# A change to a kernel

A Trainium2 kernel in raw Bass. Each change is traced through the code before it is run; then its result is given, and at the end why.

## The kernel

This version passes the check below. Parts that the changes do not touch are left out, as marked.

~~~python
from contextlib import ExitStack
import numpy as np
import concourse.bass as bass
from concourse import mybir
from concourse.alu_op_type import AluOpType as ALU
F32 = mybir.dt.float32
F16 = mybir.dt.float16
BF16 = mybir.dt.bfloat16
I32 = mybir.dt.int32
U16 = mybir.dt.uint16
U8 = mybir.dt.uint8
ACT = mybir.ActivationFunctionType
AX = mybir.AxisListType
P = 128
B, L, D, H = 2, 1024, 512, 16
HD = D // H
F = 4 * D
DT, FT = D // P, F // P
HPT = P // HD
C = 32
TB = 256
TG = B * TB
G = L // TB
NT = TG // P
NCH, CB = TG // C, TB // C
EPS = 1e-5
WS = 1024.0
LEAST = 2.0 ** -28
QB = 32
QW = 1024
EXPONENT = 0x7F800000
MAIN = [("F", 0), ("W", 0), ("F", 1), ("F", 2), ("F", 3), ("A", 0), ("U", 0), ("F", 4), ("A", 1), ("U", 1),
        ("F", 5), ("C", 1), ("X", 0), ("F", 6), ("F", 7), ("A", 2), ("U", 2), ("F", 8), ("F", 9), ("A", 3),
        ("U", 3), ("F", 10), ("S", 0), ("F", 11), ("F", 12), ("F", 13), ("F", 14), ("F", 15), ("F", 16),
        ("Y", 0), ("Y", 1), ("Y", 2), ("Y", 3)]
FFN_ITEMS = ("F", "W")
BANK_TURN = [("Ad", 0), ("Al", 0), ("U", 0), ("Ad", 1), ("Al", 1), ("U", 1), ("Ad", 2), ("Al", 2), ("U", 2),
             ("Ad", 3), ("Al", 3), ("U", 3), ("Y", 0), ("Y", 1), ("Y", 2), ("Y", 3)]
FIRST = 0
DVE_STEPS = 67
def first(g):
    return isinstance(g, int) and g == FIRST
class Tally:
    def __init__(self, sem):
        self.sem, self.base, self.n = sem, 0, 0
    def at(self, base):
        self.base, self.n = base, 0
    def mark(self, instruction):
        self.n += 1
        instruction.then_inc(self.sem, 1)
    def now(self):
        return self.base + self.n
def layer_kernel(nc, x, Wq, Wk, Wv, Wg, Wo, gamma, beta, w_up, b_up, w_dn, b_dn, ident, masks, out):
    with ExitStack() as ctx:
        def sb(name, shape, dt):
            return ctx.enter_context(nc.sbuf_tensor(name, shape, dt))
        def sem(name):
            return ctx.enter_context(nc.semaphore(name))
        wT = sb("wT", [P, 4, 2, DT, D], F16)
        woT = sb("woT", [P, 2, DT, D], F16)
        wup = sb("wup", [P, DT, F], BF16)
        wdn = sb("wdn", [P, FT, D], BF16)
# ... lines 63 to 65 left out
        row = sb("row", [P, D], F32)
        idf = sb("idf", [P, P], F32)
# ... lines 68 to 71 left out
        nat = sb("nat", [P, NT, D], F32)
        hl = sb("hl", [P, NT, 2, D], F16)
# ... lines 74 to 77 left out
        xr = sb("xr", [P, 2, D], F32)
        xnT = sb("xnT", [P, 2, DT, TG], F16)
        xpT = sb("xpT", [P, 2, DT, TG], F16)
        ynT = sb("ynT", [P, 2, DT, TG], F16)
# ... lines 82 to 84 left out
        V = sb("V", [P, DT, TG], F32)
        A = sb("A", [P, DT, NCH, C], F32)
        S = sb("S", [P, DT, B, CB + 1, HD], F32)
        Stmp = sb("Stmp", [P, DT, B, HD], F32)
        suf = sb("suf", [P, 2 * TG], F32)
        Qd = sb("Qd", [P, 2, TG], F32)
# ... lines 91 to 95 left out
        KT = sb("KT", [P, 2, TG], F32)
        hid = sb("hid", [P, 2, TG], F32)
        hh = sb("hh", [P, 2, 2, TG], F16)
        qst = ynT[:, 0, :, :].rearrange("p a b -> p (a b)").bitcast(F32)
        qx = ynT[:, 1, :, :].rearrange("p a b -> p (a b)").bitcast(F32)
        qu = hid[:, :, :].rearrange("p a b -> p (a b)")
        q0 = hh[:, 0, :, :].rearrange("p a b -> p (a b)").bitcast(BF16)
        q1 = hh[:, 1, :, :].rearrange("p a b -> p (a b)").bitcast(BF16)
        q2 = xr[:, 0, :].bitcast(BF16)
        qb = xr[:, 1, :]
        acc = [ctx.enter_context(nc.psum_tensor(f"acc{j}", [P, D], F32)) for j in range(4)]
        two = [ctx.enter_context(nc.psum_tensor(f"two{j}", [P, D], F32)) for j in range(2)]
        gla = [ctx.enter_context(nc.psum_tensor(f"gla{j}", [P, D], F32)) for j in range(2)]
        proj_bank = [two[0], two[1], gla[0], gla[1]]
        x_in = sem("x_in")
        w_in = [sem(f"w_in{m}") for m in range(5)]
        c_in = sem("c_in")
        q_in = sem("q_in")
        res_in = [sem(f"res_in{i}") for i in range(2)]
        out_done = [sem(f"out_done{i}") for i in range(2)]
        xp_copied = sem("xp_copied")
        dve_step = sem("dve_step")
# ... lines 118 to 122 left out
        row_ok = sem("row_ok")
        c_ready = sem("c_ready")
        p_ready = sem("p_ready")
        q_ready = sem("q_ready")
        q_read = sem("q_read")
        ln_stat = sem("ln_stat")
        ln_ve = sem("ln_ve")
        ln_rstd = sem("ln_rstd")
        ln_norm = sem("ln_norm")
        ln_hi = sem("ln_hi")
        ln_lo = sem("ln_lo")
# ... lines 134 to 163 left out
        up_v = w_up.rearrange("(t p) (s n) -> t s p n", p=P, n=QW)
        dn_v = w_dn.rearrange("(s u p) n -> s p u n", p=P, u=QW // D)
        SLICES = [("up", t, s) for t in range(DT) for s in range(F // QW)] + [("dn", 0, s) for s in range(FT * D // QW)]
        def tile_of(dram, g, j):
            return dram[:, j // (NT // B), bass.ds(g, 1), j % (NT // B), :].rearrange("p a d -> p (a d)")
        def ln_index(kind, g):
            if kind == "y":
                return 2 * g + 2
            return 2 * g - 1
        def transposed_index(n):
            return n - 1 if isinstance(n, int) and n == 2 * G else n
        def bank_of(kind, dt):
            return gla[BANK_TURN.index((kind, dt)) % 2]
# ... lines 177 to 183 left out
        def _(sp):
            def load_x(g):
                for b in range(B):
                    sp.dma_start(nat[:, b * 2:b * 2 + 2, :],
                                 x_g[:, b, bass.ds(g, 1), :, :].rearrange("p a j d -> p (a j) d")).then_inc(x_in, 16)
            stages = [pre, k, q, V, A]
            load_x(0)
            sp.dma_start(idf[:], ident).then_inc(c_in, 16)
            sp.dma_start(Q8[:, 0, 0:64], masks).then_inc(c_in, 16)
            sp.dma_start(gam[:], gamma.rearrange("(t p) -> p t", p=P), allow_slow_non_contiguous=True).then_inc(c_in, 16)
            sp.dma_start(bet[:], beta.rearrange("(t p) -> p t", p=P), allow_slow_non_contiguous=True).then_inc(c_in, 16)
            sp.dma_start(bup[:], b_up.rearrange("(t p) -> p t", p=P), allow_slow_non_contiguous=True).then_inc(c_in, 16)
            sp.dma_start(row[:], b_dn.rearrange("(a d) -> a d", a=1).to_broadcast([P, D])).then_inc(c_in, 16)
            for m, w in enumerate((Wg, Wk, Wq, Wv, Wo)):
                dst = stages[m][:] if m < 4 else A[:].rearrange("p a b c -> p a (b c)")
                sp.dma_start(dst, w.rearrange("(t p) n -> p t n", p=P)).then_inc(w_in[m], 16)
            for n, (kind, t, s) in enumerate(SLICES):
                if n:
                    sp.wait_ge(q_read, n)
                src, dst = (up_v[t, s], qst) if kind == "up" else (dn_v[s], qst.rearrange("p (u n) -> p u n", n=D))
                sp.dma_start(dst, src).then_inc(q_in, 16)
                if n == 1:
                    sp.wait_ge(ln_lo, 4)
                    load_x(1)
            sp.wait_ge(hl_out, 4)
            sp.dma_start(xpT[:], xnT[:]).then_inc(xp_copied, 16)
            def outputs(g, more):
                for j in range(NT):
                    sp.wait_ge(comb, 4 * (g - 1) + j + 1)
                    sp.dma_start(tile_of(out_g, g - 1, j), xr[:, j % 2, :]).then_inc(out_done[j % 2], 16)
                    if j < 2:
                        sp.wait_ge(out_done[j], 32 * (g - 1) + 16)
                        sp.dma_start(xr[:, j, :], tile_of(x_g, g - 1, j + 2)).then_inc(res_in[j], 16)
                for j in range(2):
                    sp.wait_ge(out_done[j], 32 * g)
                    if more:
                        sp.dma_start(xr[:, j, :], tile_of(x_g, g, j)).then_inc(res_in[j], 16)
            sp.wait_ge(q_ready, len(SLICES))
            for j in range(2):
                sp.dma_start(xr[:, j, :], tile_of(x_g, 0, j)).then_inc(res_in[j], 16)
            with sp.Fori(1, G) as g:
                sp.wait_ge(ln_lo, 4 * (2 * g + 1))
                load_x((g + 1) % G)
                sp.wait_ge(up_mm, 16 * g)
                sp.dma_start(xpT[:], xnT[:]).then_inc(xp_copied, 16)
                outputs(g, True)
            outputs(G, False)
        @block.gpsimd
        def _(pool):
            nc.gpsimd.memset(eps[:], EPS).then_inc(p_ready, 1)
            nc.gpsimd.memset(half[:], -0.5).then_inc(p_ready, 1)
            def layer_norm(n):
                pool.wait_ge(ln_stat, 4 * n + 4)
                nc.gpsimd.tensor_tensor(ve[:], mv[:, :, 1], eps[:], ALU.add).then_inc(ln_ve, 1)
                pool.wait_ge(ln_ve, n + 1)
                nc.gpsimd.tensor_tensor(rstd[:], ve[:], half[:], ALU.pow).then_inc(ln_rstd, 1)
                for j in range(NT):
                    pool.wait_ge(ln_hi, 4 * n + j + 1)
                    nc.gpsimd.tensor_tensor(hl[:, j, 1, :], nat[:, j, :], hl[:, j, 0, :], ALU.subtract).then_inc(ln_lo, 1)
            def residual(g, j):
                pool.wait_ge(res_in[j % 2], 32 * (g - 1) + 16 * (j // 2) + 16)
                nc.gpsimd.tensor_tensor(xr[:, j % 2, :], xr[:, j % 2, :], row[:], ALU.add).then_inc(res_ok, 1)
            def main(g, ffn, rec):
                if ffn:
                    layer_norm(ln_index("y", g - 1))
                    for j in range(2):
                        residual(g, j)
                for kind, i in MAIN:
                    if kind == "F" and ffn and i < FT:
                        n = FT * (g - 1) + i
                        pool.wait_ge(h_hi, n + 1)
                        if i >= 2:
                            pool.wait_ge(dn_mm, (FT - 1) * (g - 1) + i - 1)
                        nc.gpsimd.tensor_tensor(hh[:, i % 2, 1, :], hid[:, i % 2, :], hh[:, i % 2, 0, :],
                                                ALU.subtract).then_inc(h_lo, 1)
                    if kind == "X" and rec:
                        layer_norm(ln_index("x", g + 1))
                if ffn:
                    for j in range(2, NT):
                        residual(g, j)
            pool.wait_ge(p_ready, 2)
            layer_norm(0)
            pool.wait_ge(row_ok, 1)
            main(FIRST, False, True)
            with pool.Fori(1, G) as g:
                main(g, True, True)
            main(G, True, False)
        @block.scalar
        def _(act):
            def transposed(n, dst, j):
                act.wait_ge(hl_T, 4 * transposed_index(n) + j + 1)
                src = two[j % 2][:].bitcast(F16).rearrange("p (h t c) -> p h t c", h=2, t=DT)
                nc.scalar.activation(dst[:, :, :, j * P:(j + 1) * P], src, ACT.Copy).then_inc(hl_out, 1)
            def main(g, ffn, rec):
                if rec:
                    if not first(g):
                        act.wait_ge(xp_copied, 16 * g)
                    for j in range(NT):
                        transposed(0 if first(g) else ln_index("x", g), xnT, j)
                    if ffn:
                        act.wait_ge(y_T, 4 * g)
                    for dt in range(DT):
                        n = 16 * g + 4 * dt
                        act.wait_ge(proj, n + 1)
                        nc.scalar.activation(pre[:, dt, :], proj_bank[0][:], ACT.Sigmoid, scale=1.0 / WS).then_inc(proj_out, 1)
                        act.wait_ge(proj, n + 2)
                        nc.scalar.activation(k[:, dt, :], proj_bank[1][:], ACT.Copy, scale=1.0 / WS).then_inc(proj_out, 1)
                        act.wait_ge(proj, n + 3)
                        nc.scalar.activation(q[:, dt, :], proj_bank[2][:], ACT.Copy,
                                             scale=HD ** -0.5 / WS / WS).then_inc(proj_out, 1)
                if ffn:
                    for j in range(NT):
                        transposed(ln_index("y", g - 1), ynT, j)
                for kind, i in MAIN:
                    if kind == "F" and ffn and i < FT:
                        n = FT * (g - 1) + i
                        act.wait_ge(up_mm, n + 1)
                        if i >= 2:
                            act.wait_ge(h_lo, n - 1)
                        nc.scalar.activation(hid[:, i % 2, :], two[i % 2][:], ACT.Gelu_apprx_tanh,
                                             bias=bup[:, i:i + 1]).then_inc(h_f, 1)
                        act.wait_ge(h_f, n + 1)
                        if i >= 2:
                            act.wait_ge(dn_mm, (FT - 1) * (g - 1) + i - 1)
                        nc.scalar.activation(hh[:, i % 2, 0, :], hid[:, i % 2, :], ACT.Copy).then_inc(h_hi, 1)
                    if kind == "U" and rec:
                        act.wait_ge(u_mm, 4 * g + i + 1)
                        if ffn and i == 0:
                            act.wait_ge(carry, g)
                        nc.scalar.activation(S[:, i, :, 1:, :],
                                             bank_of("U", i)[:].rearrange("p (b c v) -> p b c v", b=B, c=CB),
                                             ACT.Copy).then_inc(u_out, 1)
                    if kind == "Y" and rec:
                        act.wait_ge(y_mm, 4 * g + i + 1)
                        nc.scalar.activation(pre[:, i, :], bank_of("Y", i)[:], ACT.Copy).then_inc(y_out, 1)
            act.wait_ge(c_ready, 1)
            for m in range(5):
                for t in range(DT):
                    n = DT * m + t
                    act.wait_ge(w_T, n + 1)
                    bank = proj_bank[n % 4]
                    if m == 4:
                        if t >= 2:
                            act.wait_ge(row_mm, t - 1)
                        nc.scalar.activation(Kd[:, :, :].rearrange("p a b -> p (a b)")[:, (t % 2) * D:(t % 2 + 1) * D],
                                             bank[:], ACT.Copy).then_inc(wo_copy, 1)
                        nc.scalar.activation(woT[:, 0, t, :], bank[:], ACT.Identity,
                                             scale=gam[:, t:t + 1]).then_inc(w_hi, 1)
                    else:
                        nc.scalar.activation(wT[:, m, 0, t, :], bank[:], ACT.Copy, scale=WS).then_inc(w_hi, 1)
            main(FIRST, False, True)
            with act.Fori(1, G) as g:
                main(g, True, True)
            main(G, True, False)
        @block.vector
        def _(dve):
            chain = Tally(dve_step)
            def link(instruction):
                chain.mark(instruction)
                dve.wait_ge(dve_step, chain.now())
# ... lines 344 to 357 left out
            def v_transposed(g, dt):
                dve.wait_ge(proj, 16 * g + 4 * dt + 4)
                nc.vector.transpose(V[:, dt, :], proj_bank[3][:]).then_inc(v_out, 1)
            def of(t, hf):
                return t[:, 2 * hf:2 * hf + 2, :].rearrange("p a b -> p (a b)")
# ... lines 363 to 371 left out
            def decays(g, hf):
                dve.wait_ge(proj_out, 12 * g + 6 * hf + 6)
                a = of(pre, hf)
                link(nc.vector.tensor_scalar(a, a, LEAST, None, ALU.max))
                pairs, s2 = blocks(a, 2), blocks(suf[:], 2)
                chain.mark(nc.vector.memset(s2[:, :, 1:2], 1.0))
                link(nc.vector.tensor_copy(s2[:, :, 0:1], pairs[:, :, 1:2]))
                link(nc.vector.tensor_tensor(pairs[:, :, 1:2], pairs[:, :, 1:2], pairs[:, :, 0:1], ALU.mult))
                double(hf, 2)
            def in_block(g, hf):
                if hf:
                    dve.wait_ge(a_d, 4 * g + 2)
                p, s = blocks(of(pre, hf), 8), blocks(suf[:], 8)
                qv, kv = blocks(of(q, hf), 8), blocks(of(k, hf), 8)
                qd, kd = (blocks(t[:].rearrange("p a b -> p (a b)"), 8) for t in (Qd, Kd))
                chain.mark(nc.vector.reciprocal(qd[:, :, 0:4], s[:, :, 0:4]))
                chain.mark(nc.vector.reciprocal(kd[:, :, 4:8], p[:, :, 4:8]))
                chain.mark(nc.vector.tensor_tensor(qd[:, :, 4:8], qv[:, :, 4:8], p[:, :, 4:8], ALU.mult))
                link(nc.vector.tensor_tensor(kd[:, :, 0:4], kv[:, :, 0:4], s[:, :, 0:4], ALU.mult))
                chain.mark(nc.vector.tensor_tensor(qd[:, :, 0:4], qd[:, :, 0:4], qv[:, :, 0:4], ALU.mult))
                nc.vector.tensor_tensor(kd[:, :, 4:8], kd[:, :, 4:8], kv[:, :, 4:8], ALU.mult).then_inc(qk_d, 1)
# ... lines 393 to 409 left out
            def rest_of_chain(g, hf):
                double(hf, 4)
                level(g, hf, 8, Q8, K8)
                double(hf, 8)
                level(g, hf, 16, Q16, K16)
                double(hf, 16)
                whole_chunk(g, hf)
# ... lines 417 to 442 left out
            def combine(g, j):
                dve.wait_ge(acc_ok, 4 * (g - 1) + j + 1)
                dve.wait_ge(res_ok, 4 * (g - 1) + j + 1)
                nc.vector.scalar_tensor_tensor(xr[:, j % 2, :], acc[j][:], 1.0 / WS, xr[:, j % 2, :],
                                               ALU.mult, ALU.add).then_inc(comb, 1)
            def quantise(n):
                kind, t, s = SLICES[n]
                dve.wait_ge(q_in, 16 * (n + 1))
                nb = QW // QB
                blk = qx.rearrange("p (n b) -> p n b", b=QB)
                amax, inv, scl = qb[:, 0:nb], qb[:, nb:2 * nb], qb[:, 2 * nb:3 * nb]
                nc.vector.transpose(qx, qst).then_inc(q_read, 1)
                dve.wait_ge(q_read, n + 1)
                link(nc.vector.tensor_reduce(amax, blk, AX.X, ALU.max, apply_absolute_value=True))
                link(nc.vector.tensor_scalar(amax, amax, 1e-30, None, ALU.max))
                e = amax.bitcast(I32)
                link(nc.vector.tensor_scalar(e, e, EXPONENT, None, ALU.bitwise_and))
                chain.mark(nc.vector.tensor_scalar(inv.bitcast(I32), e, -1.0, float(257 << 23), ALU.mult, ALU.add))
                up = 0 if kind == "up" else 10
                link(nc.vector.tensor_scalar(scl.bitcast(I32), e, float((up - 3) << 23), None, ALU.add))
                link(nc.vector.tensor_tensor(blk, blk, inv.unsqueeze(2).to_broadcast([P, nb, QB]), ALU.mult))
                link(nc.vector.tensor_scalar(qu.bitcast(I32), qx.bitcast(I32), 0x7FFFFFFF, None, ALU.bitwise_and))
                chain.mark(nc.vector.tensor_scalar(q0, qu, 0.5, None, ALU.is_ge))
                link(nc.vector.tensor_scalar(q1, qu, 1.5, None, ALU.is_ge))
                link(nc.vector.tensor_scalar(qu, qu, 2.0, 12.0, ALU.max, ALU.min))
                chain.mark(nc.vector.tensor_tensor(q0, q0, q1, ALU.add))
                high = qu.bitcast(U16).rearrange("p (n two) -> p n two", two=2)[:, :, 1]
                r = q2.bitcast(U16)
                link(nc.vector.tensor_scalar(r, high, 32.0, None, ALU.add))
                link(nc.vector.tensor_scalar(r, r, 0xFFC0, None, ALU.bitwise_and))
                link(nc.vector.tensor_tensor(q0, q0, q2, ALU.add))
                link(nc.vector.scalar_tensor_tensor(q0.rearrange("p (n b) -> p n b", b=QB),
                                                    q0.rearrange("p (n b) -> p n b", b=QB), -2.0,
                                                    scl.unsqueeze(2).to_broadcast([P, nb, QB]), ALU.add, ALU.mult))
                sign = qx.bitcast(U16).rearrange("p (n two) -> p n two", two=2)[:, :, 1]
                link(nc.vector.scalar_tensor_tensor(q0.bitcast(U16), sign, 0x8000, q0.bitcast(U16),
                                                    ALU.bitwise_and, ALU.bitwise_or))
                dst = (wup[:, t, s * QW:(s + 1) * QW] if kind == "up" else
                       wdn[:, s * (QW // D):(s + 1) * (QW // D), :].rearrange("p a b -> p (a b)"))
                nc.vector.transpose(dst, q0).then_inc(q_ready, 1)
                dve.wait_ge(q_ready, n + 1)
            def main(g, ffn, rec, slices=()):
                slices = list(slices)
                def some(n):
                    for _ in range(n):
                        if slices:
                            quantise(slices.pop(0))
                y_src = lambda j: acc[j][:]
                if ffn:
                    n = ln_index("y", g - 1)
                    statistics(n, y_src, y_T, lambda j: 4 * (g - 1) + j + 1)
                    dve.wait_ge(hl_T, 4 * transposed_index(n))
                    normalise(n, y_src)
                if rec:
                    if ffn:
                        nc.vector.tensor_copy(S[:, :, :, 0, :], S[:, :, :, CB, :]).then_inc(carry, 1)
                    v_transposed(g, 0)
                    v_transposed(g, 1)
                    decays(g, 0)
                    v_transposed(g, 2)
                    in_block(g, 0)
                    v_transposed(g, 3)
                    rest_of_chain(g, 0)
                for kind, i in MAIN:
                    if not rec and kind not in FFN_ITEMS:
                        continue
                    if kind == "C":
                        decays(g, 1)
                        in_block(g, 1)
                        rest_of_chain(g, 1)
                        some(1)
                    if kind == "X":
                        n = ln_index("x", g + 1)
                        statistics(n, lambda j: nat[:, j, :], x_in, lambda j: 32 * (g + 2))
                        dve.wait_ge(hl_T, 4 * transposed_index(n))
                        normalise(n, lambda j: nat[:, j, :])
                    if kind == "A":
                        some(1)
                        weights_out(g, i)
                    if kind == "S":
                        some(2)
                        states(g)
                    if kind == "F" and i == FT and ffn:
                        for j in range(NT):
                            combine(g, j)
                some(len(slices))
            dve.wait_ge(c_in, 96)
            chain.mark(nc.vector.tensor_copy(idh[:], idf[:]))
            chain.mark(nc.vector.tensor_copy(msk[:], Q8[:, 0, 0:64]))
            chain.mark(nc.vector.memset(K8[:], 0.0))
            chain.mark(nc.vector.memset(K16[:], 0.0))
# ... lines 534 to 540 left out
            for m in range(5):
                for t in range(DT):
                    dve.wait_ge(w_hi, DT * m + t + 1)
                    bank = proj_bank[(DT * m + t) % 4]
                    dst, hi, s = ((woT[:, 1, t, :], woT[:, 0, t, :], gam[:, t:t + 1]) if m == 4 else
                                  (wT[:, m, 1, t, :], wT[:, m, 0, t, :], WS))
                    nc.vector.scalar_tensor_tensor(dst, bank[:], s, hi, ALU.mult, ALU.subtract).then_inc(w_lo, 1)
            dve.wait_ge(row_mm, DT)
            nc.vector.tensor_tensor(row[:], row[:], acc[0][:], ALU.add).then_inc(row_ok, 1)
            dve.wait_ge(w_T, 5 * DT)
            link(nc.vector.memset(A[:], 0.0))
            main(FIRST, False, True, range(len(SLICES)))
            before = chain.now()
            with dve.Fori(1, G) as g:
                chain.at(before + (g - 1) * DVE_STEPS)
# ... lines 556 to 560 left out
        def _(pe):
# ... lines 562 to 613 left out
            def tiles(dst, lhsT, rhs, start=True, stop=True):
                for i in range(HPT):
                    r = slice(HD * i, HD * (i + 1))
                    last = nc.tensor.matmul(dst[r], lhsT[r], rhs[r], start=start, stop=stop)
                return last
# ... lines 619 to 637 left out
                    last = tiles(bank_of("U", dt)[:, r], KT[:, dt % 2, r], V[:, dt, r])
                last.then_inc(u_mm, 1)
            def outputs(g, dt):
                wait_apart(pe, *turn(g, "Y", dt), (a_l_out, 4 * g + dt + 1), (s_ok, g + 1))
                for c in range(NCH):
                    r = slice(C * c, C * (c + 1))
                    tiles(bank_of("Y", dt)[:, r], V[:, dt, r], A[:, dt, c, :], True, False)
                    last = tiles(bank_of("Y", dt)[:, r], S[:, dt, c // CB, c % CB, :], q[:, dt, r], False, True)
                last.then_inc(y_mm, 1)
            def main(g, ffn, rec):
                if rec:
                    for j in range(NT):
                        halves_T(0 if first(g) else ln_index("x", g), j)
                if ffn:
                    for j in range(NT):
                        pe.wait_ge(y_out, 4 * g)
                        for t in range(DT):
                            last = nc.tensor.transpose(acc[j][:, t * P:(t + 1) * P], pre[:, t, j * P:(j + 1) * P], idf[:])
                        last.then_inc(y_T, 1)
                if rec:
                    pe.wait_ge(hl_out, (4 if first(g) else 4 * ln_index("x", g) + 4))
                    for dt in range(DT):
                        project(g, dt)
                    pe.wait_ge(proj_out, 12 * g + 12)
                    pe.wait_ge(v_out, 4 * g + 4)
                if ffn:
                    n = ln_index("y", g - 1)
                    for j in range(NT):
                        halves_T(n, j)
                for kind, i in MAIN:
                    if kind == "F" and ffn:
                        if i == 0:
                            pe.wait_ge(hl_out, 4 * transposed_index(ln_index("y", g - 1)) + 4)
                            pe.wait_ge(xp_copied, 16 * g)
                            pe.wait_ge(q_ready, len(SLICES))
                        if i < FT:
                            up(g, i)
                        if i:
                            down(g, i - 1)
                    if kind == "W" and ffn:
                        output_projection(g)
                    if kind == "A" and rec:
                        weights(g, i)
                    if kind == "U" and rec:
                        chunk_states(g, i)
                    if kind == "Y" and rec:
                        outputs(g, i)
                if ffn and rec:
                    pe.wait_ge(comb, 4 * g)
            pe.wait_ge(c_in, 96)
            for m in range(5):
                pe.wait_ge(w_in[m], 16)
                stage = (pre, k, q, V, A)[m]
                for t in range(DT):
# ... lines 692 to 695 left out
                    for o in range(DT):
                        src = stage[:, o, t * P:(t + 1) * P] if m < 4 else stage[:, o, :, :].rearrange("p a b -> p (a b)")[:, t * P:(t + 1) * P]
                        last = nc.tensor.transpose(bank[:, o * P:(o + 1) * P], src, idf[:])
                    last.then_inc(w_T, 1)
                    if m == 4:
                        pe.wait_ge(wo_copy, t + 1)
                        mm = nc.tensor.matmul(acc[0][:], Qd[:].rearrange("p a b -> p (a b)")[:, t * P:(t + 1) * P],
                                              Kd[:].rearrange("p a b -> p (a b)")[:, (t % 2) * D:(t % 2 + 1) * D],
                                              start=(t == 0), stop=(t == DT - 1))
                        mm.then_inc(row_mm, 1)
            pe.wait_ge(w_lo, 5 * DT)
            main(FIRST, False, True)
            with pe.Fori(1, G) as g:
                main(g, True, True)
            main(G, True, False)
_INS = ["L0_attn_x", "L0_attn_Wq", "L0_attn_Wk", "L0_attn_Wv", "L0_attn_Wg", "L0_attn_Wo", "L0_attn_gamma",
# ... lines 712 to 719 left out
    return np.eye(P, dtype=np.float32), np.concatenate([in_block, level8, level16], axis=1).astype(np.float32)
def kernel(**inputs):
# ... lines 722 to 729 left out
    for name, a in named:
        arrays[f"in_{name}_dram"] = a
        args.append(nc.dram_tensor(f"in_{name}_dram", a.shape, _mybir.dt.from_np(a.dtype), kind="ExternalInput").ap())
    out = nc.dram_tensor("out_0_dram", (B, L, D), _mybir.dt.float32, kind="ExternalOutput").ap()
# ... lines 734 to 737 left out
~~~

## The check

Each version is built for the chip and then run in the instruction-level simulator with its race detector on. The run must end, and the outputs must be finite and agree with the reference within bounds. A version can fail by a data race, a semaphore race, a deadlock, NaN or inf, wrong values, a read of memory that it has not written, or a refusal by the build. The simulator fills memory that was never written with NaN and refuses most reads of bytes that still belong to an earlier tile.

## Change 1, to the kernel above

~~~diff
--- before.py
+++ after.py
@@ -29,13 +29,15 @@
 QB = 32
 QW = 1024
 EXPONENT = 0x7F800000
+LEAST_EXPONENT = float(int(np.float32(1e-30).view(np.int32)) & EXPONENT)
 MAIN = [("F", 0), ("W", 0), ("F", 1), ("F", 2), ("F", 3), ("A", 0), ("U", 0), ("F", 4), ("A", 1), ("U", 1),
-        ("F", 5), ("C", 1), ("X", 0), ("F", 6), ("F", 7), ("A", 2), ("U", 2), ("F", 8), ("F", 9), ("A", 3),
-        ("U", 3), ("F", 10), ("S", 0), ("F", 11), ("F", 12), ("F", 13), ("F", 14), ("F", 15), ("F", 16),
+        ("F", 5), ("C", 1), ("F", 6), ("F", 7), ("A", 2), ("U", 2), ("F", 8), ("F", 9), ("A", 3),
+        ("U", 3), ("X", 0), ("F", 10), ("S", 0), ("F", 11), ("X", 1), ("F", 12), ("F", 13), ("F", 14), ("F", 15), ("F", 16),
         ("Y", 0), ("Y", 1), ("Y", 2), ("Y", 3)]
 FFN_ITEMS = ("F", "W")
 BANK_TURN = [("Ad", 0), ("Al", 0), ("U", 0), ("Ad", 1), ("Al", 1), ("U", 1), ("Ad", 2), ("Al", 2), ("U", 2),
              ("Ad", 3), ("Al", 3), ("U", 3), ("Y", 0), ("Y", 1), ("Y", 2), ("Y", 3)]
+QUANTISE_AT = {("A", 0): 1, ("A", 1): 1, ("C", 1): 2, ("A", 2): 1, ("A", 3): 1, ("S", 0): 3}
 FIRST = 0
 DVE_STEPS = 67
 def first(g):
@@ -50,6 +52,13 @@
         instruction.then_inc(self.sem, 1)
     def now(self):
         return self.base + self.n
+class Steps:
+    def __init__(self):
+        self.next = 0
+    def run(self, step, n):
+        for _ in range(n):
+            step(self.next)
+            self.next += 1
 def layer_kernel(nc, x, Wq, Wk, Wv, Wg, Wo, gamma, beta, w_up, b_up, w_dn, b_dn, ident, masks, out):
     with ExitStack() as ctx:
         def sb(name, shape, dt):
@@ -96,21 +105,23 @@
         KT = sb("KT", [P, 2, TG], F32)
         hid = sb("hid", [P, 2, TG], F32)
         hh = sb("hh", [P, 2, 2, TG], F16)
-        qst = ynT[:, 0, :, :].rearrange("p a b -> p (a b)").bitcast(F32)
-        qx = ynT[:, 1, :, :].rearrange("p a b -> p (a b)").bitcast(F32)
-        qu = hid[:, :, :].rearrange("p a b -> p (a b)")
-        q0 = hh[:, 0, :, :].rearrange("p a b -> p (a b)").bitcast(BF16)
-        q1 = hh[:, 1, :, :].rearrange("p a b -> p (a b)").bitcast(BF16)
-        q2 = xr[:, 0, :].bitcast(BF16)
-        qb = xr[:, 1, :]
+        qst = ynT[:].rearrange("p h a b -> p h (a b)").bitcast(F32)
+        qy = hid[:].rearrange("p a b -> p (a b)")
+        qm = hh[:].rearrange("p f h b -> p f (h b)").bitcast(BF16)
+        qsign = xr[:].bitcast(BF16)
+        qabs = xpT[:, 0, 0:2, :].rearrange("p a b -> p (a b)").bitcast(BF16)
+        qsmall = xpT[:, 0, 2:4, :].rearrange("p a b -> p (a b)").bitcast(BF16)
+        qblk = sb("qblk", [P, 4, QW // QB], F32)
+        idb = sb("idb", [P, P], BF16)
         acc = [ctx.enter_context(nc.psum_tensor(f"acc{j}", [P, D], F32)) for j in range(4)]
         two = [ctx.enter_context(nc.psum_tensor(f"two{j}", [P, D], F32)) for j in range(2)]
         gla = [ctx.enter_context(nc.psum_tensor(f"gla{j}", [P, D], F32)) for j in range(2)]
         proj_bank = [two[0], two[1], gla[0], gla[1]]
+        back = acc[3][:].bitcast(BF16)
         x_in = sem("x_in")
         w_in = [sem(f"w_in{m}") for m in range(5)]
         c_in = sem("c_in")
-        q_in = sem("q_in")
+        q_in = [sem(f"q_in{i}") for i in range(2)]
         res_in = [sem(f"res_in{i}") for i in range(2)]
         out_done = [sem(f"out_done{i}") for i in range(2)]
         xp_copied = sem("xp_copied")
@@ -123,8 +134,15 @@
         row_ok = sem("row_ok")
         c_ready = sem("c_ready")
         p_ready = sem("p_ready")
+        q_T = sem("q_T")
+        q_y = sem("q_y")
+        q_abs = sem("q_abs")
+        q_sign = sem("q_sign")
+        q_m = sem("q_m")
+        q_small = sem("q_small")
+        q_code = sem("q_code")
+        q_TT = sem("q_TT")
         q_ready = sem("q_ready")
-        q_read = sem("q_read")
         ln_stat = sem("ln_stat")
         ln_ve = sem("ln_ve")
         ln_rstd = sem("ln_rstd")
@@ -194,18 +212,23 @@
             sp.dma_start(bet[:], beta.rearrange("(t p) -> p t", p=P), allow_slow_non_contiguous=True).then_inc(c_in, 16)
             sp.dma_start(bup[:], b_up.rearrange("(t p) -> p t", p=P), allow_slow_non_contiguous=True).then_inc(c_in, 16)
             sp.dma_start(row[:], b_dn.rearrange("(a d) -> a d", a=1).to_broadcast([P, D])).then_inc(c_in, 16)
+            def load_slice(n):
+                kind, t, s = SLICES[n]
+                src = up_v[t, s] if kind == "up" else dn_v[s]
+                dst = qst[:, n % 2, :] if kind == "up" else qst[:, n % 2, :].rearrange("p (u n) -> p u n", n=D)
+                sp.dma_start(dst, src).then_inc(q_in[n % 2], 16)
             for m, w in enumerate((Wg, Wk, Wq, Wv, Wo)):
                 dst = stages[m][:] if m < 4 else A[:].rearrange("p a b c -> p a (b c)")
                 sp.dma_start(dst, w.rearrange("(t p) n -> p t n", p=P)).then_inc(w_in[m], 16)
-            for n, (kind, t, s) in enumerate(SLICES):
-                if n:
-                    sp.wait_ge(q_read, n)
-                src, dst = (up_v[t, s], qst) if kind == "up" else (dn_v[s], qst.rearrange("p (u n) -> p u n", n=D))
-                sp.dma_start(dst, src).then_inc(q_in, 16)
-                if n == 1:
-                    sp.wait_ge(ln_lo, 4)
-                    load_x(1)
+                if m in (1, 2):
+                    load_slice(m - 1)
+            sp.wait_ge(ln_lo, 4)
+            load_x(1)
+            for n in range(2, len(SLICES)):
+                sp.wait_ge(q_T, n - 1)
+                load_slice(n)
             sp.wait_ge(hl_out, 4)
+            sp.wait_ge(q_ready, len(SLICES))
             sp.dma_start(xpT[:], xnT[:]).then_inc(xp_copied, 16)
             def outputs(g, more):
                 for j in range(NT):
@@ -218,7 +241,6 @@
                     sp.wait_ge(out_done[j], 32 * g)
                     if more:
                         sp.dma_start(xr[:, j, :], tile_of(x_g, g, j)).then_inc(res_in[j], 16)
-            sp.wait_ge(q_ready, len(SLICES))
             for j in range(2):
                 sp.dma_start(xr[:, j, :], tile_of(x_g, 0, j)).then_inc(res_in[j], 16)
             with sp.Fori(1, G) as g:
@@ -232,22 +254,39 @@
         def _(pool):
             nc.gpsimd.memset(eps[:], EPS).then_inc(p_ready, 1)
             nc.gpsimd.memset(half[:], -0.5).then_inc(p_ready, 1)
-            def layer_norm(n):
+            def low_halves(n):
+                for j in range(NT):
+                    pool.wait_ge(ln_hi, 4 * n + j + 1)
+                    nc.gpsimd.tensor_tensor(hl[:, j, 1, :], nat[:, j, :], hl[:, j, 0, :], ALU.subtract).then_inc(ln_lo, 1)
+            def layer_norm(n, low=True):
                 pool.wait_ge(ln_stat, 4 * n + 4)
                 nc.gpsimd.tensor_tensor(ve[:], mv[:, :, 1], eps[:], ALU.add).then_inc(ln_ve, 1)
                 pool.wait_ge(ln_ve, n + 1)
                 nc.gpsimd.tensor_tensor(rstd[:], ve[:], half[:], ALU.pow).then_inc(ln_rstd, 1)
-                for j in range(NT):
-                    pool.wait_ge(ln_hi, 4 * n + j + 1)
-                    nc.gpsimd.tensor_tensor(hl[:, j, 1, :], nat[:, j, :], hl[:, j, 0, :], ALU.subtract).then_inc(ln_lo, 1)
+                if low:
+                    low_halves(n)
             def residual(g, j):
                 pool.wait_ge(res_in[j % 2], 32 * (g - 1) + 16 * (j // 2) + 16)
                 nc.gpsimd.tensor_tensor(xr[:, j % 2, :], xr[:, j % 2, :], row[:], ALU.add).then_inc(res_ok, 1)
+            def quantise(i):
+                if i >= len(SLICES):
+                    return
+                pool.wait_ge(q_abs, i + 1)
+                pool.wait_ge(q_m, i + 1)
+                if i:
+                    pool.wait_ge(q_code, i)
+                nc.gpsimd.tensor_scalar(qsmall, qabs, 0.5, None, ALU.is_ge).then_inc(q_small, 1)
+                nc.gpsimd.tensor_scalar(qabs, qabs, 1.5, -2.0, ALU.is_ge, ALU.add).then_inc(q_small, 1)
+                pool.wait_ge(q_small, 3 * i + 2)
+                nc.gpsimd.tensor_tensor(qsmall, qsmall, qabs, ALU.add).then_inc(q_small, 1)
             def main(g, ffn, rec):
                 if ffn:
                     layer_norm(ln_index("y", g - 1))
                     for j in range(2):
                         residual(g, j)
+                if first(g):
+                    for _ in range(DT):
+                        steps.run(quantise, 1)
                 for kind, i in MAIN:
                     if kind == "F" and ffn and i < FT:
                         n = FT * (g - 1) + i
@@ -256,13 +295,20 @@
                             pool.wait_ge(dn_mm, (FT - 1) * (g - 1) + i - 1)
                         nc.gpsimd.tensor_tensor(hh[:, i % 2, 1, :], hid[:, i % 2, :], hh[:, i % 2, 0, :],
                                                 ALU.subtract).then_inc(h_lo, 1)
-                    if kind == "X" and rec:
-                        layer_norm(ln_index("x", g + 1))
+                    if kind == "X" and i == 0 and rec:
+                        layer_norm(ln_index("x", g + 1), low=False)
+                    if kind == "X" and i == 1 and rec:
+                        low_halves(ln_index("x", g + 1))
+                    if first(g):
+                        steps.run(quantise, QUANTISE_AT.get((kind, i), 0))
                 if ffn:
                     for j in range(2, NT):
                         residual(g, j)
+            steps = Steps()
             pool.wait_ge(p_ready, 2)
             layer_norm(0)
+            for m in range(5):
+                steps.run(quantise, 1)
             pool.wait_ge(row_ok, 1)
             main(FIRST, False, True)
             with pool.Fori(1, G) as g:
@@ -274,6 +320,22 @@
                 act.wait_ge(hl_T, 4 * transposed_index(n) + j + 1)
                 src = two[j % 2][:].bitcast(F16).rearrange("p (h t c) -> p h t c", h=2, t=DT)
                 nc.scalar.activation(dst[:, :, :, j * P:(j + 1) * P], src, ACT.Copy).then_inc(hl_out, 1)
+            def quantise(i):
+                if i < len(SLICES):
+                    cut = qy.bitcast(BF16).rearrange("p (n two) -> p n two", two=2)[:, :, 1]
+                    act.wait_ge(q_y, i + 1)
+                    if i:
+                        act.wait_ge(q_small, 3 * i)
+                    nc.scalar.activation(qabs, cut, ACT.Abs).then_inc(q_abs, 1)
+                    if i >= 2:
+                        act.wait_ge(q_code, i - 1)
+                    nc.scalar.activation(qsign[:, i % 2, :], cut, ACT.Sign).then_inc(q_sign, 1)
+                if i >= 2:
+                    kind, t, s = SLICES[i - 2]
+                    dst = (wup[:, t, s * QW:(s + 1) * QW] if kind == "up" else
+                           wdn[:, s * (QW // D):(s + 1) * (QW // D), :].rearrange("p a b -> p (a b)"))
+                    act.wait_ge(q_TT, i - 1)
+                    nc.scalar.activation(dst, back, ACT.Copy).then_inc(q_ready, 1)
             def main(g, ffn, rec):
                 if rec:
                     if not first(g):
@@ -291,6 +353,8 @@
                         act.wait_ge(proj, n + 3)
                         nc.scalar.activation(q[:, dt, :], proj_bank[2][:], ACT.Copy,
                                              scale=HD ** -0.5 / WS / WS).then_inc(proj_out, 1)
+                        if first(g):
+                            steps.run(quantise, 1)
                 if ffn:
                     for j in range(NT):
                         transposed(ln_index("y", g - 1), ynT, j)
@@ -316,6 +380,9 @@
                     if kind == "Y" and rec:
                         act.wait_ge(y_mm, 4 * g + i + 1)
                         nc.scalar.activation(pre[:, i, :], bank_of("Y", i)[:], ACT.Copy).then_inc(y_out, 1)
+                    if first(g):
+                        steps.run(quantise, QUANTISE_AT.get((kind, i), 0))
+            steps = Steps()
             act.wait_ge(c_ready, 1)
             for m in range(5):
                 for t in range(DT):
@@ -331,6 +398,7 @@
                                              scale=gam[:, t:t + 1]).then_inc(w_hi, 1)
                     else:
                         nc.scalar.activation(wT[:, m, 0, t, :], bank[:], ACT.Copy, scale=WS).then_inc(w_hi, 1)
+                steps.run(quantise, 1)
             main(FIRST, False, True)
             with act.Fori(1, G) as g:
                 main(g, True, True)
@@ -445,48 +513,52 @@
                 dve.wait_ge(res_ok, 4 * (g - 1) + j + 1)
                 nc.vector.scalar_tensor_tensor(xr[:, j % 2, :], acc[j][:], 1.0 / WS, xr[:, j % 2, :],
                                                ALU.mult, ALU.add).then_inc(comb, 1)
-            def quantise(n):
-                kind, t, s = SLICES[n]
-                dve.wait_ge(q_in, 16 * (n + 1))
+            def quantise(i):
                 nb = QW // QB
-                blk = qx.rearrange("p (n b) -> p n b", b=QB)
-                amax, inv, scl = qb[:, 0:nb], qb[:, nb:2 * nb], qb[:, 2 * nb:3 * nb]
-                nc.vector.transpose(qx, qst).then_inc(q_read, 1)
-                dve.wait_ge(q_read, n + 1)
-                link(nc.vector.tensor_reduce(amax, blk, AX.X, ALU.max, apply_absolute_value=True))
-                link(nc.vector.tensor_scalar(amax, amax, 1e-30, None, ALU.max))
-                e = amax.bitcast(I32)
-                link(nc.vector.tensor_scalar(e, e, EXPONENT, None, ALU.bitwise_and))
-                chain.mark(nc.vector.tensor_scalar(inv.bitcast(I32), e, -1.0, float(257 << 23), ALU.mult, ALU.add))
-                up = 0 if kind == "up" else 10
-                link(nc.vector.tensor_scalar(scl.bitcast(I32), e, float((up - 3) << 23), None, ALU.add))
-                link(nc.vector.tensor_tensor(blk, blk, inv.unsqueeze(2).to_broadcast([P, nb, QB]), ALU.mult))
-                link(nc.vector.tensor_scalar(qu.bitcast(I32), qx.bitcast(I32), 0x7FFFFFFF, None, ALU.bitwise_and))
-                chain.mark(nc.vector.tensor_scalar(q0, qu, 0.5, None, ALU.is_ge))
-                link(nc.vector.tensor_scalar(q1, qu, 1.5, None, ALU.is_ge))
-                link(nc.vector.tensor_scalar(qu, qu, 2.0, 12.0, ALU.max, ALU.min))
-                chain.mark(nc.vector.tensor_tensor(q0, q0, q1, ALU.add))
-                high = qu.bitcast(U16).rearrange("p (n two) -> p n two", two=2)[:, :, 1]
-                r = q2.bitcast(U16)
-                link(nc.vector.tensor_scalar(r, high, 32.0, None, ALU.add))
-                link(nc.vector.tensor_scalar(r, r, 0xFFC0, None, ALU.bitwise_and))
-                link(nc.vector.tensor_tensor(q0, q0, q2, ALU.add))
-                link(nc.vector.scalar_tensor_tensor(q0.rearrange("p (n b) -> p n b", b=QB),
-                                                    q0.rearrange("p (n b) -> p n b", b=QB), -2.0,
-                                                    scl.unsqueeze(2).to_broadcast([P, nb, QB]), ALU.add, ALU.mult))
-                sign = qx.bitcast(U16).rearrange("p (n two) -> p n two", two=2)[:, :, 1]
-                link(nc.vector.scalar_tensor_tensor(q0.bitcast(U16), sign, 0x8000, q0.bitcast(U16),
-                                                    ALU.bitwise_and, ALU.bitwise_or))
-                dst = (wup[:, t, s * QW:(s + 1) * QW] if kind == "up" else
-                       wdn[:, s * (QW // D):(s + 1) * (QW // D), :].rearrange("p a b -> p (a b)"))
-                nc.vector.transpose(dst, q0).then_inc(q_ready, 1)
-                dve.wait_ge(q_ready, n + 1)
-            def main(g, ffn, rec, slices=()):
-                slices = list(slices)
-                def some(n):
-                    for _ in range(n):
-                        if slices:
-                            quantise(slices.pop(0))
+                def blk(ap):
+                    return ap.rearrange("p (n b) -> p n b", b=QB)
+                if i < len(SLICES):
+                    kind, t, s = SLICES[i]
+                    amax, inv, scl = qblk[:, 0, :], qblk[:, 1, :], qblk[:, 2 + i % 2, :]
+                    dve.wait_ge(q_T, i + 1)
+                    up = 0 if kind == "up" else 10
+                    for h in range(2):
+                        r = slice(h * nb // 2, (h + 1) * nb // 2)
+                        chain.mark(nc.vector.tensor_reduce(amax[:, r], blk(acc[h][:]), AX.X, ALU.max,
+                                                           apply_absolute_value=True))
+                    dve.wait_ge(dve_step, chain.now())
+                    e = amax.bitcast(I32)
+                    link(nc.vector.tensor_scalar(e, e, EXPONENT, None, ALU.bitwise_and))
+                    link(nc.vector.tensor_scalar(scl.bitcast(I32), e, LEAST_EXPONENT, float((up - 3) << 23), ALU.max, ALU.add))
+                    link(nc.vector.tensor_scalar(inv.bitcast(I32), scl.bitcast(I32), -1.0, float((254 + up) << 23), ALU.mult, ALU.add))
+                    if i:
+                        dve.wait_ge(q_sign, i)
+                    for h in range(2):
+                        r = slice(h * nb // 2, (h + 1) * nb // 2)
+                        y = nc.vector.tensor_tensor(blk(qy[:, h * D:(h + 1) * D]), blk(acc[h][:]),
+                                                    inv[:, r].unsqueeze(2).to_broadcast([P, nb // 2, QB]), ALU.mult)
+                        if h:
+                            y.then_inc(q_y, 1)
+                if 1 <= i <= len(SLICES):
+                    n = i - 1
+                    m = qm[:, n % 2, :]
+                    scl = qblk[:, 2 + n % 2, :].bitcast(BF16).rearrange("p (n two) -> p n two", two=2)[:, :, 1:2]
+                    dve.wait_ge(q_small, 3 * n + 3)
+                    link(nc.vector.tensor_tensor(m, m, qsmall, ALU.add))
+                    link(nc.vector.tensor_tensor(blk(m), blk(m), scl.to_broadcast([P, nb, QB]), ALU.mult))
+                    dve.wait_ge(q_sign, n + 1)
+                    nc.vector.tensor_tensor(m, m, qsign[:, n % 2, :], ALU.mult).then_inc(q_code, 1)
+                if i < len(SLICES):
+                    m = qm[:, i % 2, :]
+                    dve.wait_ge(q_abs, i + 1)
+                    if i >= 2:
+                        dve.wait_ge(q_TT, i - 1)
+                    link(nc.vector.tensor_scalar(m, qabs, 2.0, 12.0, ALU.max, ALU.min))
+                    bits = m.bitcast(U16)
+                    link(nc.vector.tensor_scalar(bits, bits, 32.0, None, ALU.add))
+                    nc.vector.tensor_scalar(bits, bits, 0xFFC0, None, ALU.bitwise_and).then_inc(q_m, 1)
+                    dve.wait_ge(q_m, i + 1)
+            def main(g, ffn, rec):
                 y_src = lambda j: acc[j][:]
                 if ffn:
                     n = ln_index("y", g - 1)
@@ -496,12 +568,17 @@
                 if rec:
                     if ffn:
                         nc.vector.tensor_copy(S[:, :, :, 0, :], S[:, :, :, CB, :]).then_inc(carry, 1)
+                    more = 1 if first(g) else 0
                     v_transposed(g, 0)
+                    steps.run(quantise, more)
                     v_transposed(g, 1)
+                    steps.run(quantise, more)
                     decays(g, 0)
                     v_transposed(g, 2)
+                    steps.run(quantise, more)
                     in_block(g, 0)
                     v_transposed(g, 3)
+                    steps.run(quantise, more)
                     rest_of_chain(g, 0)
                 for kind, i in MAIN:
                     if not rec and kind not in FFN_ITEMS:
@@ -510,23 +587,23 @@
                         decays(g, 1)
                         in_block(g, 1)
                         rest_of_chain(g, 1)
-                        some(1)
-                    if kind == "X":
+                    if kind == "X" and i == 0:
                         n = ln_index("x", g + 1)
                         statistics(n, lambda j: nat[:, j, :], x_in, lambda j: 32 * (g + 2))
                         dve.wait_ge(hl_T, 4 * transposed_index(n))
                         normalise(n, lambda j: nat[:, j, :])
                     if kind == "A":
-                        some(1)
                         weights_out(g, i)
                     if kind == "S":
-                        some(2)
                         states(g)
                     if kind == "F" and i == FT and ffn:
                         for j in range(NT):
                             combine(g, j)
-                some(len(slices))
+                    if first(g):
+                        steps.run(quantise, QUANTISE_AT.get((kind, i), 0))
+            steps = Steps()
             dve.wait_ge(c_in, 96)
+            chain.mark(nc.vector.tensor_copy(idb[:], idf[:]))
             chain.mark(nc.vector.tensor_copy(idh[:], idf[:]))
             chain.mark(nc.vector.tensor_copy(msk[:], Q8[:, 0, 0:64]))
             chain.mark(nc.vector.memset(K8[:], 0.0))
@@ -545,11 +622,12 @@
                     dst, hi, s = ((woT[:, 1, t, :], woT[:, 0, t, :], gam[:, t:t + 1]) if m == 4 else
                                   (wT[:, m, 1, t, :], wT[:, m, 0, t, :], WS))
                     nc.vector.scalar_tensor_tensor(dst, bank[:], s, hi, ALU.mult, ALU.subtract).then_inc(w_lo, 1)
+                steps.run(quantise, 1)
             dve.wait_ge(row_mm, DT)
-            nc.vector.tensor_tensor(row[:], row[:], acc[0][:], ALU.add).then_inc(row_ok, 1)
+            nc.vector.tensor_tensor(row[:], row[:], acc[2][:], ALU.add).then_inc(row_ok, 1)
             dve.wait_ge(w_T, 5 * DT)
             link(nc.vector.memset(A[:], 0.0))
-            main(FIRST, False, True, range(len(SLICES)))
+            main(FIRST, False, True)
             before = chain.now()
             with dve.Fori(1, G) as g:
                 chain.at(before + (g - 1) * DVE_STEPS)
@@ -644,6 +722,22 @@
                     tiles(bank_of("Y", dt)[:, r], V[:, dt, r], A[:, dt, c, :], True, False)
                     last = tiles(bank_of("Y", dt)[:, r], S[:, dt, c // CB, c % CB, :], q[:, dt, r], False, True)
                 last.then_inc(y_mm, 1)
+            def quantise(i):
+                if i < len(SLICES):
+                    pe.wait_ge(q_in[i % 2], 16 * (i // 2 + 1))
+                    if i:
+                        pe.wait_ge(q_y, i)
+                    for b in range(QW // P):
+                        last = nc.tensor.transpose(acc[b // 4][:, (b % 4) * P:(b % 4 + 1) * P],
+                                                   qst[:, i % 2, b * P:(b + 1) * P], idf[:])
+                    last.then_inc(q_T, 1)
+                if i >= 2:
+                    pe.wait_ge(q_code, i - 1)
+                    if i >= 3:
+                        pe.wait_ge(q_ready, i - 2)
+                    for b in range(QW // P):
+                        last = nc.tensor.transpose(back[:, b * P:(b + 1) * P], qm[:, i % 2, b * P:(b + 1) * P], idb[:])
+                    last.then_inc(q_TT, 1)
             def main(g, ffn, rec):
                 if rec:
                     for j in range(NT):
@@ -658,6 +752,8 @@
                     pe.wait_ge(hl_out, (4 if first(g) else 4 * ln_index("x", g) + 4))
                     for dt in range(DT):
                         project(g, dt)
+                        if first(g):
+                            steps.run(quantise, 1)
                     pe.wait_ge(proj_out, 12 * g + 12)
                     pe.wait_ge(v_out, 4 * g + 4)
                 if ffn:
@@ -682,8 +778,11 @@
                         chunk_states(g, i)
                     if kind == "Y" and rec:
                         outputs(g, i)
+                    if first(g):
+                        steps.run(quantise, QUANTISE_AT.get((kind, i), 0))
                 if ffn and rec:
                     pe.wait_ge(comb, 4 * g)
+            steps = Steps()
             pe.wait_ge(c_in, 96)
             for m in range(5):
                 pe.wait_ge(w_in[m], 16)
@@ -699,10 +798,11 @@
                     last.then_inc(w_T, 1)
                     if m == 4:
                         pe.wait_ge(wo_copy, t + 1)
-                        mm = nc.tensor.matmul(acc[0][:], Qd[:].rearrange("p a b -> p (a b)")[:, t * P:(t + 1) * P],
+                        mm = nc.tensor.matmul(acc[2][:], Qd[:].rearrange("p a b -> p (a b)")[:, t * P:(t + 1) * P],
                                               Kd[:].rearrange("p a b -> p (a b)")[:, (t % 2) * D:(t % 2 + 1) * D],
                                               start=(t == 0), stop=(t == DT - 1))
                         mm.then_inc(row_mm, 1)
+                steps.run(quantise, 1)
             pe.wait_ge(w_lo, 5 * DT)
             main(FIRST, False, True)
             with pe.Fori(1, G) as g:
~~~

### Trace

1. Hunks in order.
- Constants: `LEAST_EXPONENT`; ("X", 0) moved after ("U", 3); new ("X", 1) after ("F", 11); `QUANTISE_AT`; `Steps`.
- Buffers: `qst` now both halves of ynT, `qy` on hid, `qm` on hh, `qsign` on xr, `qabs`/`qsmall` on xpT; new `qblk` (512 B) and `idb` (256 B); `back` on acc[3].
- Semaphores: two `q_in`, new `q_T` to `q_TT`, `q_read` gone.
- SP: slices 0 and 1 load among the weights; the `q_ready` wait moves before the xpT copy.
- Pool: `low_halves` split out; `quantise`.
- ACT: `quantise` (Abs, Sign, final copy).
- DVE: `quantise` rewritten; idb copy; the row sum reads acc[2].
- PE: `quantise` (transposes in and back); row matmul into acc[2].

2. Shapes. There are 4*2 + 16*512/1024 = 16 slices. ynT viewed as [P,2,2048] F16 becomes [P,2,1024] F32. hh gives `qm` [P,2,1024] BF16, xr gives `qsign` [P,2,1024], and each xpT piece gives [P,1024]. acc[3] holds 2 KiB, so `back` is 1024 bf16, exactly one bank. Each fits. SBUF grows by 768 B; shapes are left out, so no total can be formed.

3. Number of steps. The output copy handles `SLICES[i - 2]`, so i must reach 17, which is 18 steps. Each engine runs 5 in setup, 4 in projection, and 1+1+2+1+1+3 = 9 in MAIN: 18. `q_ready` reaches 16, meeting SP and PE.

4. Staging. Slice n goes to slot n%2. For n=2, SP waits `q_T` 1, when PE has read slice 0; for n=15 it waits 14, covering slice 13. PE step i waits `q_in[i % 2]` for 16*(i//2+1): step 0 gives 16, step 2 gives 32, step 15 gives 128. Can two DMAs share one count? Slice n+2 is issued after `q_T` n+1, hence after PE saw slice n's full count. The mixed-count hazard is absent.

5. PSUM. PE step i writes acc[0] and acc[1] after `q_y` i; DVE increments `q_y` on its last read of the earlier step. `back` is rewritten at i≥3 after `q_ready` i-2: at i=3, slice 0's copy is done. Row accumulation moved to acc[2], which quantising never touches, so its matmul group over t stays unbroken by another transpose. Main(1) writes acc[3] after `y_out` 4, which ACT raises after its step 17 copy. The Trainium skill's PSUM page says 1- or 2-byte transposes write in word pairs; each 128-wide block is even, unit-step and word aligned, so elements land in place.

6. SBUF reuse.
- qy: DVE step i waits `q_sign` i; ACT issues Abs before Sign, on an engine the skill's PSUM page calls strict FIFO.
- qabs: ACT waits `q_small` 3i, Pool's final operation of step i-1; Pool itself waited `q_m`, so DVE's clamp had read qabs.
- qsmall: Pool waits `q_code` i, after DVE added slice i-1.
- qsign slot: ACT waits `q_code` i-1, covering slice i-2.
- qm slot: DVE waits `q_TT` i-1, covering PE's read of slice i-2.
- scl slot: only DVE touches it, and `link` waits after its write and after each read of it.

On Pool, the third operation reads results of two, and `pool.wait_ge(q_small, 3 * i + 2)` requires both. No overwrite between engines is left loose.

7. Is there a cycle inside a step? PE step i needs DVE and ACT step i-1. DVE's first part needs PE step i and ACT i-1. ACT's Abs needs that first part (`q_y` i+1). DVE's second part needs Pool i-1, its third `q_abs` from ACT i and `q_TT` i-1 from PE i. Pool i needs ACT i and DVE i. At i=0 the negative waits are guarded; at 16 and 17 the missing parts wait only on `q_code` 15/16 and `q_TT`. Acyclic.

8. Is there a cycle with surrounding work? In setup PE, ACT and DVE all place step m after weight m; Pool runs five steps before `row_ok`, which DVE raises after its fifth. SP waits `ln_lo` 4 before slice 2; this needs DVE's normalise(0), presumably in the omitted lines ahead of the m loop, since PE's first `halves_T(0)` needs it. In main(0), step 5+dt follows projection dt on PE and ACT, and `v_transposed(dt)` on DVE; `decays(0,0)` needs `proj_out` 6, which ACT reaches before its step 6 code. A, C and S use one order on all engines. The dispatch holds as far as printed waits show.

9. Arithmetic. scl = exponent + up - 3 and inv = 254 + up - scl = 257 - exponent, as before; all are multiples of 2^23 exact in fp32. The 128x128 transpose still groups 32 rows per column, and the return transpose restores positions. Thresholds 0.5 and 1.5 survive truncation to bf16 unchanged. With |y| < 0.5: 2 + 0 - 2 = 0; between: 1; above: the rounded value. Sign of zero multiplies zero. scl is a power of two, so its high half is exact bf16. Results equal the old ones apart from the sign of zero.

10. First reads. `idb` is written by DVE before many linked steps; PE first reads it after `q_code` 1. `qst` is filled under `q_in`, `qsmall` under `q_small`. GpSimd operands are all SBUF. ACT only reads PSUM as F16/BF16.

11. Handover. SP waits `q_ready` 16 before copying into xpT and, later in its program, before loading xr. The last qabs and qsmall accesses lead through `q_code`, `q_TT` and `q_ready`. hid, hh and ynT are next written by ACT after its step 17.

12. Layer norm move. In g≥1 Pool's F10 now follows X0, which needs DVE statistics after `weights_out(3)`; PE reaches A3 having needed only F9 and earlier. X1 needs `ln_hi` from DVE X0, before `states`. PE's down(12) waits for Pool F12, which follows X1. Could normalise(8) overtake `low_halves(7)`, whose transposes are skipped? It needs Pool's `ln_rstd` of norm 8, later on Pool's queue. Cores there may drift, but `ve` waits on `ln_stat`/`ln_ve`, and four F operations with their own waits now intervene. DVE chain counts in the loop are unaltered, so 67 stands.

13. Weighing: nothing found fails on printed lines. The riskiest new access is the in-place rewrite of qabs by Pool between ACT and DVE, closed by `pool.wait_ge(q_m, i + 1)` and ACT's `act.wait_ge(q_small, 3 * i)`. Remaining doubt lies in omitted helpers and SBUF room. The forecast is a pass.

Verdict before the run: it passes the check (chance of passing: 82 in 100).

### Result

The version passed the check.

## Why change 1 passed

A near version failed with a semaphore race:

~~~text
SemaphoreRace: PE (I-2426) waits for semaphore $107 q_in >= 16, which can be met by SP (I-62) (incremented it to 16) and also by SP (I-64) (incremented it to 32): on hardware the wait may pass after either.
~~~

From that version to this one:

~~~diff
--- before.py
+++ after.py
@@ -122,5 +122,5 @@
         w_in = [sem(f"w_in{m}") for m in range(5)]
         c_in = sem("c_in")
-        q_in = sem("q_in")
+        q_in = [sem(f"q_in{i}") for i in range(2)]
         res_in = [sem(f"res_in{i}") for i in range(2)]
         out_done = [sem(f"out_done{i}") for i in range(2)]
@@ -217,5 +217,5 @@
                 src = up_v[t, s] if kind == "up" else dn_v[s]
                 dst = qst[:, n % 2, :] if kind == "up" else qst[:, n % 2, :].rearrange("p (u n) -> p u n", n=D)
-                sp.dma_start(dst, src).then_inc(q_in, 16)
+                sp.dma_start(dst, src).then_inc(q_in[n % 2], 16)
             for m, w in enumerate((Wg, Wk, Wq, Wv, Wo)):
                 dst = stages[m][:] if m < 4 else A[:].rearrange("p a b c -> p a (b c)")
@@ -226,5 +226,4 @@
             load_x(1)
             for n in range(2, len(SLICES)):
-                sp.wait_ge(q_in, 16 * n)
                 sp.wait_ge(q_T, n - 1)
                 load_slice(n)
@@ -548,4 +547,5 @@
                     link(nc.vector.tensor_tensor(m, m, qsmall, ALU.add))
                     link(nc.vector.tensor_tensor(blk(m), blk(m), scl.to_broadcast([P, nb, QB]), ALU.mult))
+                    dve.wait_ge(q_sign, n + 1)
                     nc.vector.tensor_tensor(m, m, qsign[:, n % 2, :], ALU.mult).then_inc(q_code, 1)
                 if i < len(SLICES):
@@ -725,5 +725,5 @@
             def quantise(i):
                 if i < len(SLICES):
-                    pe.wait_ge(q_in, 16 * (i + 1))
+                    pe.wait_ge(q_in[i % 2], 16 * (i // 2 + 1))
                     if i:
                         pe.wait_ge(q_y, i)
~~~

The easiest place to break was the staging of weight slices. Two loads are in flight at once, because SP calls `load_slice(m - 1)` for m = 1 and 2 without waiting for anything to consume the first. PE must know that its own slice has landed.

The version keeps this right with `q_in = [sem(f"q_in{i}") for i in range(2)]` and `pe.wait_ge(q_in[i % 2], 16 * (i // 2 + 1))`. Slice n reuses the semaphore of slice n-2 only after SP's `sp.wait_ge(q_T, n - 1)` in its load loop, that is, after PE has passed its wait for the earlier slice and transposed it. So one load at most is outstanding per semaphore.

The near version had one `q_in` and `pe.wait_ge(q_in, 16 * (i + 1))`. Its message names the two SP increments, to 16 and to 32, that can meet PE's wait for 16. Its extra `sp.wait_ge(q_in, 16 * n)` began at n = 2, after slices 0 and 1 were both issued, so it could not separate them.

The deciding rule is in the message and in the Trainium skill's DMA page: DMAs in flight together that share a semaphore can fill each other's count, so where a wait counts only some of them, each in-flight slot needs its own.

On a chip. No chip run of this version is shown, and a pass in the simulator leaves that open.

The trace in hindsight. The forecast was right. Step 4 decided it: slots, counts (16, 32, 128) and the `q_T` order recount correctly, and it names the shared-count hazard that the near version met.

Step 6 closes the qsign slot by `q_code` i-1, which covers reuse, but omits `dve.wait_ge(q_sign, n + 1)`, which at i = 16, where DVE's first part and its `q_sign` wait are skipped, orders DVE's read after ACT's Sign; the near version lacked that line too, though its message does not concern it.

Step 12 is true but looser than it need be in "PE reaches A3 having needed only F9 and earlier": at F9 `down(g, i - 1)` handles item 8, so Pool's F8 is the latest needed, if `down`, whose body is left out, waits for that item's `h_lo`.

Step 7 is false in "wait only on `q_code` 15/16 and `q_TT`": at 16 and 17 PE also waits for `q_ready` 14 and 15, and DVE's step 16 waits for `q_small` 48 and `q_sign` 16. All of these come from earlier steps, so "Acyclic" stands. Step 11 leaves out Pool, which writes the low halves of hh, after its `h_hi` wait.

Steps 8 and 12 rested on left-out helpers; the pass settles their deadlock doubts in the simulator, and the SBUF-room doubt of steps 2 and 13.

To carry over. When a change puts two DMA loads in flight ahead of one consumer that waits for them one at a time, check that each in-flight slot has its own semaphore and that the slot's next load is ordered after the consumer's wait for the previous one or, as far as the count goes, after the previous load's increments.
